# A change to a kernel

A Trainium2 kernel in raw Bass. Each change is traced through the code before it is run; then its result is given, and at the end why.

## The inputs

The reference program's inputs, by name, type and shape:

~~~text
L0_attn_hidden_states: float32 [8, 512, 128]
L0_attn_Wq: float32 [128, 128]
L0_attn_Wk: float32 [128, 128]
L0_attn_Wv: float32 [128, 128]
L0_attn_Wo: float32 [128, 128]
L0_ffn_gate_w: float32 [8, 128]
L0_ffn_expert_bias: float32 [8]
L0_ffn_w_up: float32 [8, 176, 128]
L0_ffn_w_down: float32 [8, 128, 176]
L0_ffn_shared_w_up: float32 [176, 128]
L0_ffn_shared_w_down: float32 [128, 176]
~~~

## The kernel

This version passes the check below. Parts that the changes do not touch are left out, as marked.

~~~python
from contextlib import ExitStack
import numpy as np
import concourse.bass as bass
from concourse import mybir
F32 = mybir.dt.float32
BF16 = mybir.dt.bfloat16
U32 = mybir.dt.uint32
ALU = mybir.AluOpType
ACT = mybir.ActivationFunctionType
AX = mybir.AxisListType
P = 128
BATCH, SEQ, DIM = 8, 512, 128
HEADS = 16
HEAD = DIM // HEADS
CHUNKS = SEQ // P
GROUP = 4
GROUPS = HEADS // GROUP
EXPERTS, HID = 8, 176
TAIL = HID - P
TAIL_ROWS = 64
PAIRS = EXPERTS // 2
EPS = 1e-5
PARTS = 3
Q_PART = [0, 0, 0, 1, 2, 1]
K_PART = [2, 1, 0, 0, 0, 1]
SCORE_ROWS = HEAD * len(Q_PART)
MAX_ROWS = 96
NEG_ROW = 96
EXP_ROWS = NEG_ROW + PARTS
LEAD = 7
VCOLS = 32
STACKS = 2 * PARTS
BF16_ONES = float(np.array([0x3F803F80], np.uint32).view(np.float32)[0])
SCALE = float(HEAD) ** 0.5
(UT1, OT, Y, X1T, GATE, SH_TAIL, SH_MAIN, XE0, XE1, XE2, UP0, UP1, UPT0, XE3, UP2, UP3, UPT1,
 UP4, UP5, UPT2, UP6, UP7, UPT3) = range(23)
POST_USES = 24
XE_USE = [XE0, XE1, XE2, XE3]
UP_USE = [(UP0, UP1, UPT0), (UP2, UP3, UPT1), (UP4, UP5, UPT2), (UP6, UP7, UPT3)]
AUX_FIRST, AUX_USES = 5, 9
AUX_BASE = AUX_FIRST + 8 - AUX_USES
AUX_PROJ = [0, 1, 2, 3, 5]
AUX_NEGMAX = {1: 4, 2: 6, 3: 7}
AUX_DOWN = 8
def build_layer(nc, x, x_t, rope, consts, w_qkv, w_o, gate_w, bias, up_main, up_tail, down_main, down_tail,
                sh_up, sh_down, out):
    with ExitStack() as ctx:
        def sb(name, shape, dt=F32):
            return ctx.enter_context(nc.sbuf_tensor(name, shape, dt))
        def psum(name, shape, dt=F32):
            return ctx.enter_context(nc.psum_tensor(name, shape, dt))
        def sem(name):
            return ctx.enter_context(nc.semaphore(name))
        exp_ps = psum("exp_ps", [P, 2, SEQ])
        max_ps = psum("max_ps", [P, 2, SEQ])
        pv_ps = psum("pv_ps", [P, SEQ])
        aux_ps = psum("aux_ps", [P, SEQ])
        post_ps = psum("post_ps", [P, 2, SEQ])
        q_op = sb("q_op", [P, HEADS, SEQ], BF16)
        k_op = sb("k_op", [P, HEADS, SEQ], BF16)
        v_op = sb("v_op", [P, 2, CHUNKS * HEADS, VCOLS])
        probs = sb("probs", [P, 2, GROUP, CHUNKS, SEQ])
        xt = sb("xt", [P, SEQ])
        xtok = sb("xtok", [P, CHUNKS, DIM])
        cos_sin = sb("cos_sin", [P, 2, SEQ])
        turned = sb("turned", [P, 2, 2, SEQ])
# ... lines 67 to 124 left out
        weights_cast = sem("weights_cast")
        ones_set = sem("ones_set")
        k_ones_set = sem("k_ones_set")
        ident_cast = sem("ident_cast")
        xt_loaded = sem("xt_loaded")
        xtok_loaded = sem("xtok_loaded")
        proj_filled = sem("proj_filled")
        negrow_filled = sem("negrow_filled")
        aux_drained = sem("aux_drained")
        rope_done = sem("rope_done")
        part0_done = sem("part0_done")
        remain_done = sem("remain_done")
        part1_done = sem("part1_done")
        part2_done = sem("part2_done")
        stacked = sem("stacked")
        placed = [sem(f"placed{g}") for g in range(GROUPS)]
        max_filled = sem("max_filled")
        max_taken = sem("max_taken")
        negsplit = sem("negsplit")
# ... lines 144 to 165 left out
        ROUTE_STEPS = 7
        def at_least(eng, s, value):
            if isinstance(value, int) and value <= 0:
                return
            eng.wait_ge(s, value)
        def proj_bank(first, k):
            return (exp_ps, max_ps)[k // 2][:, k % 2, :] if first and k < 4 else aux_ps[:, :]
        def down_bank(c):
            return max_ps[:, 0, :] if isinstance(c, int) and c == BATCH - 1 else aux_ps[:, :]
        def negmax_bank(g):
            return (post_ps[:, 1, :] if g == 0 else aux_ps[:, :]).bitcast(BF16)[0:12, 0:SEQ]
        def max_bank(c, first=False):
            return (exp_ps if first and c >= 2 else max_ps)[:, c % 2, :]
        def aux_proj(b, k):
            if isinstance(b, int) and b <= 1:
                return k if b == 0 else AUX_FIRST + AUX_PROJ[k]
            return AUX_USES * b + (AUX_BASE - AUX_USES + AUX_PROJ[k])
        def aux_negmax(b, g, last):
            n = g - 1 if last else AUX_NEGMAX[g]
            return AUX_FIRST + n if isinstance(b, int) and b == 0 else AUX_USES * b + (AUX_BASE + n)
        def aux_down(c):
            if isinstance(c, int) and c >= BATCH - 2:
                return AUX_USES * (BATCH - 1) + (AUX_BASE + GROUPS - 1 + (c - (BATCH - 2)))
            return AUX_USES * c + (AUX_USES + AUX_BASE + AUX_DOWN)
        def post_full(c, n):
            return POST_USES * c + (n + 2)
        def u_half0_full(b):
            return POST_USES * b + 1
        def wait_post_bank(eng, c, n):
            rows = 1 if isinstance(c, int) and c == BATCH - 1 else 2
            at_least(eng, post_drained[n % 2], (13 * c + (n // 2 + 1)) if n % 2 == 0 else (12 * c + (n // 2 + rows)))
        def wait_post_drained(eng, c, n):
            rows = 1 if isinstance(c, int) and c == BATCH - 1 else 2
            eng.wait_ge(post_drained[n % 2],
                        (13 * c + (n // 2 + 2)) if n % 2 == 0 else (12 * c + (n // 2 + rows + 1)))
        def wait_negmax0_drained(eng, b, before=0):
            at_least(eng, post_drained[1], 1 - before if isinstance(b, int) and b == 0 else 12 * b - (10 + before))
        stack_dram = nc.dram_tensor("stack_dram", (2, 2, len(Q_PART), P, SEQ), BF16, kind="Internal").ap()
# ... lines 204 to 206 left out
        def stack_part(queue, b, par, which, n):
            queue.wait_ge((part0_done, part1_done, part2_done)[n], 2 * b + which + 1)
            slots = [slot for slot, part_of in enumerate((Q_PART, K_PART)[which]) if part_of == n]
            apart = slots[1] - slots[0] if len(slots) > 1 else 1
            dst = stack_dram[par, which, slots[0]:slots[-1] + 1:apart].rearrange("t p s -> p t s")
            src = part[:, which, n, :].unsqueeze(1).to_broadcast([P, len(slots), SEQ])
            queue.dma_start(dst, src).then_inc(stacked, 16)
        def place_part(queue, par, which, g):
            heads = slice(GROUP * g, GROUP * g + GROUP)
            rows = stack_dram[par, which].rearrange("t (d h) s -> (t d) h s", h=HEADS)
            queue.dma_start((q_op, k_op)[which][0:SCORE_ROWS, heads, :], rows[:, heads, :]).then_inc(placed[g], 16)
        def place_negmax_row(queue, g, j):
            queue.dma_start(q_op[NEG_ROW:NEG_ROW + PARTS, GROUP * g + j, :],
                            negrow[PARTS * j:PARTS * j + PARTS, g % 2, :]).then_inc(negmax_placed[g % 2], 16)
        block = ctx.enter_context(nc.Block())
        @block.sync
        def _(sp):
            def load_xt(b):
                at_least(sp, proj_filled, 5 * b)
                sp.dma_start(xt[:, :], xt_v[b]).then_inc(xt_loaded, 16)
            def load_xtok(c):
                at_least(sp, stats_done[0], 4 * c)
                sp.dma_start(xtok[:, :, :], x_v[c]).then_inc(xtok_loaded, 16)
            def stack_q_k(b, par):
                if not isinstance(b, int) or b >= 2:
                    sp.wait_ge(placed[GROUPS - 1], 32 * (b - 1))
                for which, n in ((0, 0), (0, 1), (1, 0), (0, 2), (1, 1), (1, 2)):
                    stack_part(sp, b, par, which, n)
            def place(b, par, g):
                if g == 0:
                    sp.wait_ge(stacked, 16 * STACKS * (b + 1))
                at_least(sp, exp_filled, 64 * (b - 1) + 16 * (g + 1))
                for which in range(2):
                    place_part(sp, par, which, g)
            def place_negmax(b, g, last=False):
                if g == 0:
                    wait_negmax0_drained(sp, b)
                else:
                    sp.wait_ge(aux_drained, aux_negmax(b, g, last) + 1)
                for j in range(GROUP):
                    place_negmax_row(sp, g, j)
            def iteration(b, par, first, last):
                if not first:
                    if not last:
                        load_xt(b + 1)
                    load_xtok(b - 1)
                    place(b, par, 3)
                place_negmax(b, 1, last)
                if not last:
                    stack_q_k(b + 1, 1 - par)
                place_negmax(b, 2, last)
                if not last:
                    place(b + 1, 1 - par, 0)
                    place(b + 1, 1 - par, 1)
                place_negmax(b, 3, last)
                if not last:
                    place(b + 1, 1 - par, 2)
                    place_negmax(b + 1, 0)
            load_xt(0)
            sp.dma_start(wqkv_sb[:, 0:2, :], w_qkv[0:2].rearrange("j d o -> d j o")).then_inc(q_w_loaded, 16)
            sp.dma_start(ident[:, :], consts[:, 0:P]).then_inc(tables_loaded, 16)
            sp.dma_start(eid[:, :, :], consts[:, P:P + CHUNKS * EXPERTS].rearrange("p (c e) -> p c e", c=CHUNKS))\
              .then_inc(tables_loaded, 16)
            for n in range(PARTS):
                stack_part(sp, 0, 0, 0, n)
            sp.wait_ge(ones_set, 6)
            sp.wait_ge(stacked, 16 * STACKS)
            place_part(sp, 0, 0, 0)
            sp.wait_ge(k_ones_set, 1)
            for g in range(1, GROUPS):
                place(0, 0, g)
            load_xt(1)
            wait_negmax0_drained(sp, 0)
            for j in range(2):
                place_negmax_row(sp, 0, j)
# ... lines 282 to 286 left out
            load_xtok(BATCH - 1)
            sp.wait_ge(norm_step[1], 4 * BATCH)
            sp.dma_start(out_v[BATCH - 1], y_out[:, :, :]).then_inc(last_stored, 16)
            sp.wait_ge(last_stored, 16)
            sp.wait_ge(stored, 16 * (BATCH - 1))
        @block.tensor
        def _(pe):
            mm = nc.tensor.matmul
            def project(b, first, k):
# ... lines 296 to 304 left out
                if k < 4:
                    mm(proj_bank(first, k), wqkv_sb[:, k, :], xt[:, :], start=True, stop=True).then_inc(proj_filled, 1)
                    return
                for c in range(CHUNKS):
                    last = mm(aux_ps[:, P * c:P * c + P], xt[:, P * c:P * c + P], wqkv_sb[:, 4, :],
                              start=True, stop=True)
                last.then_inc(proj_filled, 1)
            def max_scores(b, h, c, first=False):
                if h % GROUP == 0 and c == 0:
                    pe.wait_ge(placed[h // GROUP], 32 * b + 32)
                at_least(pe, max_taken, 64 * b + (4 * h + c - (3 if first else 1)))
                mm(max_bank(c, first), q_op[0:MAX_ROWS, h, P * c:P * c + P], k_op[0:MAX_ROWS, h, :],
                   start=True, stop=True).then_inc(max_filled, 1)
            def exp_scores(b, h, c):
                if h % GROUP == 0 and c == 0:
                    g = h // GROUP
                    pe.wait_ge(negmax_placed[g % 2], 128 * b + 64 * (g // 2 + 1))
                at_least(pe, probs_ready, 64 * b + (4 * h + c - 1))
                mm(exp_ps[:, c % 2, :], k_op[0:EXP_ROWS, h, P * c:P * c + P], q_op[0:EXP_ROWS, h, :],
                   start=True, stop=True).then_inc(exp_filled, 1)
            def negmax_rows(b, g, last=False):
                pe.wait_ge(negsplit, 16 * b + 4 * (g + 1))
                if g == 0:
                    wait_negmax0_drained(pe, b, before=1)
                else:
                    pe.wait_ge(aux_drained, aux_negmax(b, g, last))
                rows = negmax_bank(g)
                for c in range(CHUNKS):
                    t = nc.tensor.transpose(rows[:, P * c:P * c + P],
                                            negpart[:, g % 2, c].rearrange("p j n -> p (j n)"), ident_bf[:, :])
                t.then_inc(negrow_filled, 1)
            def values(b, par, g, c, half):
                if g < 0:
                    par = 1 - par
                if g == 0 and c == 0 and half == 0:
                    pe.wait_ge(aux_drained, v_drained[0])
                opens, closes = g % 2 == 0 and c == 0, g % 2 == 1 and c == CHUNKS - 1
                if (opens and half == 1) or (closes and half == 0):
# ... lines 343 to 354 left out
            def transposes(dst, src, filled):
                for c in range(CHUNKS):
                    t = nc.tensor.transpose(dst[:, P * c:P * c + P], src(c), ident[:, :])
                t.then_inc(filled, 1)
            def u_half0(b):
                pe.wait_ge(u_ready, 2 * b + 1)
                at_least(pe, post_drained[0], 13 * b)
                transposes(post_ps[:, 0, :], lambda c: u_sb[:, 0, P * c:P * c + P], post_filled)
            def down(c, tokens, parts):
                bank = down_bank(c)
                for part_of in parts:
                    for k in tokens:
                        dst, tok = bank[:, P * k:P * k + P], slice(P * k, P * k + P)
                        if part_of == SHARED:
                            if k == 0:
                                if not (isinstance(c, int) and c == BATCH - 1):
                                    pe.wait_ge(aux_drained, aux_down(c))
                                pe.wait_ge(sh_ready, 2 * c + 2)
                                mm(bank, q_op[64:MAX_ROWS, 0, 0:P], q_op[64:MAX_ROWS, 0, :], start=True, stop=False)
# ... lines 374 to 442 left out
            def misc(b, at, first, last):
                if not last and at in PROJ_AT:
                    project(b + 1, False, PROJ_AT[at])
                if at in NEGMAX_AT:
                    g = NEGMAX_AT[at]
                    if g:
                        negmax_rows(b, g, last)
                    elif not last:
                        negmax_rows(b + 1, 0)
                if not first:
                    for n in POST_AT.get(at, ()):
                        post(b - 1, n)
                if at == U_HALF0_AT:
                    u_half0(b)
                if not first:
                    for tokens, parts in DOWN_AT.get(at, ()):
                        down(b - 1, tokens, parts)
# ... lines 460 to 478 left out
            for k in range(5):
                project(0, True, k)
            pe.wait_ge(aux_drained, 5)
            pe.wait_ge(k_ones_set, 1)
            pe.wait_ge(ones_set, 6)
# ... lines 484 to 508 left out
            down(BATCH - 1, range(CHUNKS), (3,))
        @block.scalar
        def _(act):
            def probabilities(b, s, c):
                act.wait_ge(exp_filled, 64 * b + (4 * s + c + 1))
                g = s // GROUP
                if s % GROUP == 0:
                    at_least(act, pv_done, 16 * b + (4 * (g - 2) + c + 1))
                nc.scalar.activation(probs[:, g % 2, s % GROUP, c, :], exp_ps[:, c % 2, :], ACT.Exp,
                                     scale=SCALE).then_inc(probs_ready, 1)
            def take_v(b, par, first):
                act.wait_ge(proj_filled, 5 * b + 5)
                if first:
                    act.wait_ge(ones_set, 6)
                at_least(act, pv_done, 16 * (b - 1))
                src = aux_ps[:, :].rearrange("p (a w j d) -> p w a j d", w=2, j=GROUP, d=HEAD)
                dst = v_op[:, par, :, :].rearrange("p (a w j) n -> p w a j n", w=2, j=GROUP)
                for w in range(2):
                    off = (HEAD + 1) * w
                    m = nc.scalar.activation(dst[:, w, :, :, off:off + HEAD], src[:, w], ACT.Copy)
                m.then_inc(aux_drained, 1)
            def take_negmax_rows(b, g):
                act.wait_ge(negrow_filled, 4 * b + g + 1)
                at_least(act, negmax_placed[g % 2], 128 * b + 64 * (g // 2))
                done = post_drained[1] if g == 0 else aux_drained
                nc.scalar.activation(negrow[:, g % 2, :], negmax_bank(g), ACT.Copy).then_inc(done, 1)
            def first_part(b, which):
                act.wait_ge(rope_done, 2 * b + which + 1)
                at_least(act, stacked, 16 * STACKS * b)
                nc.scalar.activation(part[:, which, 0, :], roped[:, which, :], ACT.Copy).then_inc(part0_done, 1)
            def second_part(b, which):
                act.wait_ge(remain_done, 2 * b + which + 1)
                nc.scalar.activation(part[:, which, 1, :], remain[:, which, :], ACT.Copy).then_inc(part1_done, 1)
            def take_u(b, half):
                act.wait_ge(pv_done, 16 * b + 8 * (half + 1))
                at_least(act, post_filled, POST_USES * (b - 1) + 1 if half == 0 else POST_USES * b)
                nc.scalar.activation(u_sb[:, half, :], pv_ps[:, :], ACT.Copy).then_inc(u_ready, 1)
            def post(c, n):
                act.wait_ge(post_filled, post_full(c, n))
                bank = post_ps[:, n % 2, :]
                done = post_drained[n % 2]
                if n == OT:
                    nc.scalar.activation(ot_sb[:, :], bank, ACT.Copy).then_inc(done, 1)
                elif n == X1T:
                    nc.scalar.activation(x1t[:, :], bank, ACT.Copy).then_inc(done, 1)
                elif n == GATE:
                    at_least(act, route_step, ROUTE_STEPS * c)
# ... lines 556 to 561 left out
                elif n in XE_USE:
                    pair = XE_USE.index(n)
                    nc.scalar.activation(xet[:, 2 * pair:2 * pair + 2, :].rearrange("p e s -> p (e s)"),
                                         bank.bitcast(BF16), ACT.Copy).then_inc(done, 1)
                else:
                    pair = [n in uses for uses in UP_USE].index(True)
                    kind = UP_USE[pair].index(n)
                    if kind == 0:
                        at_least(act, hid_ready, 4 * c + max(pair - 1, 0))
                    nc.scalar.activation(relu_bf[:, pair % 2, kind, :], bank, ACT.Relu).then_inc(done, 1)
            def square_shared(c):
                wait_post_drained(act, c, SH_TAIL)
                wait_post_drained(act, c, SH_MAIN)
                nc.scalar.activation(sh_hid[:, 0, :], sh_relu[:, 0, :], ACT.Square).then_inc(sh_ready, 1)
                nc.scalar.activation(sh_hid[:, 1, 0:SEQ // 2], sh_relu[:, 1, 0:SEQ // 2], ACT.Square).then_inc(sh_ready, 1)
            def misc(b, par, at, first, last):
                if at == TAKE_U_AT[0]:
                    take_u(b, 0)
                if at == TAKE_U_AT[1] and not first:
                    take_u(b - 1, 1)
                if not last:
                    if PROJ_AT.get(at) == 4:
                        take_v(b + 1, 1 - par, False)
                    if at in FIRST_PART_AT:
                        first_part(b + 1, FIRST_PART_AT.index(at))
                    if at in SECOND_PART_AT:
                        second_part(b + 1, SECOND_PART_AT.index(at))
                if at in NEGMAX_AT:
                    g = NEGMAX_AT[at]
                    if g:
                        take_negmax_rows(b, g)
                    elif not last:
                        take_negmax_rows(b + 1, 0)
                if not first:
                    for n in POST_AT.get(at, ()):
                        if n in ACT_POST:
                            post(b - 1, n)
                    if at == SHARED_AT:
                        square_shared(b - 1)
            def iteration(b, par, first, last):
                for s in range(HEADS):
                    for c in range(CHUNKS):
                        probabilities(b, s, c)
                        misc(b, par, (s, c), first, last)
            act.dma_start(wqkv_sb[:, 2:5, :], w_qkv[2:5].rearrange("j d o -> d j o")).then_inc(kv_w_loaded, 16)
            act.dma_start(cos_sin[:, :, :], rope.rearrange("j d s -> d j s")).then_inc(tables_loaded, 16)
            first_part(0, 0)
            first_part(0, 1)
# ... lines 610 to 643 left out
        def _(dve):
            def wait_alone(s, value):
                dve.wait_ge(s, value)
                nc.vector.memset(carrier[:, :], 0.0)
            def row_max(b, h, c, first=False):
                dve.wait_ge(max_filled, 64 * b + (4 * h + c + 1))
                j = h % GROUP
                nc.vector.tensor_reduce(negmax[:, (h // GROUP) % 2, c, j:j + 1], max_bank(c, first),
                                        AX.X, ALU.max, negate=True).then_inc(max_taken, 1)
            def split_negmax(b, g, k):
# ... lines 654 to 656 left out
                if k == 0:
                    dve.wait_ge(max_taken, 64 * b + 16 * (g + 1))
                    at_least(dve, negrow_filled, 4 * b + (g - 1))
                    nc.vector.tensor_copy(dst[0], m).then_inc(negsplit, 1)
                    return
                dve.wait_ge(negsplit, 16 * b + 4 * g + k)
                if k == 1:
                    nc.vector.tensor_tensor(r, m, dst[0], ALU.subtract).then_inc(negsplit, 1)
                elif k == 2:
                    nc.vector.tensor_copy(dst[1], r).then_inc(negsplit, 1)
                else:
                    nc.vector.tensor_tensor(dst[2], r, dst[1], ALU.subtract).then_inc(negsplit, 1)
            def turn(b, k, first=False):
                dve.wait_ge(proj_filled, 5 * b + k + 1)
                at_least(dve, part2_done, 2 * b)
                nc.vector.tensor_tensor(turned[:, k // 2, k % 2, :], proj_bank(first, k), cos_sin[:, k % 2, :],
                                        ALU.mult).then_inc(aux_drained, 1)
            def denominators(c, half):
                dve.wait_ge(post_filled, post_full(c, UT1) if half else u_half0_full(c))
                v = post_ps[:, 0, :].rearrange("p (a n) -> p a n", n=VCOLS)
                nc.vector.reciprocal(recip[:, half], v[:, :, HEAD:2 * HEAD + 2:HEAD + 1]).then_inc(recip_done, 1)
            def normalise_o(c, half):
                v = post_ps[:, 0, :].rearrange("p (a n) -> p a n", n=VCOLS)
                dve.wait_ge(recip_done, 2 * c + half + 1)
                at_least(dve, post_filled, POST_USES * c)
                for w in range(2):
                    lo = (HEAD + 1) * w
                    src = v[:, :, lo:lo + HEAD].rearrange("p (k j) d -> p k j d", j=GROUP)
                    r = recip[:, half, :, w:w + 1].rearrange("p (k j) o -> p k j o", j=GROUP)
                    first_head = HEAD * (2 * GROUP * half + GROUP * w)
                    dst = o_sb[:, :, first_head:first_head + GROUP * HEAD].rearrange("p k (j d) -> p k j d", j=GROUP)
                    m = nc.vector.tensor_tensor(dst, src, r.to_broadcast([P, CHUNKS, GROUP, HEAD]), ALU.mult)
                m.then_inc(post_drained[0], 1)
            def residual(c, which):
# ... lines 691 to 699 left out
                nc.vector.tensor_tensor(res[:, which].rearrange("p c d -> p (c d)"), bank,
                                        other[:, :, :].rearrange("p c d -> p (c d)"), ALU.add)\
                  .then_inc((post_drained[Y % 2], aux_drained)[which], 1)
            def statistics(c, which, chunks=range(CHUNKS)):
                if chunks[0] == 0:
                    if which == 0:
                        wait_post_drained(dve, c, Y)
                    else:
                        dve.wait_ge(aux_drained, aux_down(c) + 1)
                for k in chunks:
                    nc.vector.bn_stats(stats[:, which, k, :], res[:, which, k, :]).then_inc(stats_done[which], 1)
            def mean_and_variance(c, which):
                wait_alone(stats_done[which], 4 * c + 4)
                for k in range(CHUNKS):
                    nc.vector.bn_aggr(mv[:, which, k, :], stats[:, which, k, :]).then_inc(aggr_done[which], 1)
            def route(c, k):
                base = ROUTE_STEPS * c
                if k == 0:
                    wait_post_drained(dve, c, GATE)
                    nc.vector.tensor_scalar(gden[:, :, :], gexp[:, :, :], 1.0, None, ALU.add).then_inc(route_step, 1)
                elif k == 1:
                    dve.wait_ge(route_step, base + 1)
# ... lines 722 to 751 left out
            def take_xet(c, n):
                dve.wait_ge(post_filled, post_full(c, n))
                pair = XE_USE.index(n)
                nc.vector.tensor_copy(xet[:, 2 * pair:2 * pair + 2, :].rearrange("p e s -> p (e s)"),
                                      post_ps[:, n % 2, :].bitcast(BF16)).then_inc(post_drained[n % 2], 1)
            def square_hidden(c, pair):
                for n in UP_USE[pair][1:]:
                    wait_post_drained(dve, c, n)
                src = relu_bf[:, pair % 2].rearrange("p k s -> p (k s)")
                nc.vector.tensor_tensor(hid[:, pair].rearrange("p k s -> p (k s)"), src, src, ALU.mult)\
                  .then_inc(hid_ready, 1)
            def centre_and_scale(which):
# ... lines 764 to 773 left out
                nc.vector.tensor_tensor((x1, y_out)[which][:, :, :], res[:, which],
                                        rstd[:, which, :].unsqueeze(2).to_broadcast([P, CHUNKS, DIM]), ALU.mult)\
                  .then_inc(norm_step[which], 2)
            def scale_second_experts():
                c = BATCH - 1
                dve.wait_ge(gated_ready, BATCH)
                dve.wait_ge(norm_step[0], 4 * BATCH)
                for pair in range(PAIRS):
                    dve.wait_ge(post_filled, post_full(c, XE_USE[pair - 2]) if pair >= 2 else POST_USES * c)
                    e = 2 * pair + 1
                    nc.vector.tensor_tensor(xe[:, pair % 2, 1], x1[:, :, :],
                                            gated[:, :, e:e + 1].to_broadcast([P, CHUNKS, DIM]), ALU.mult)\
                      .then_inc(xe_ready_dve, 1)
            def misc(b, at, first, last):
                s, c = at
                if not last and PROJ_AT.get(at, 4) < 4:
                    turn(b + 1, PROJ_AT[at])
                k = CHUNKS * (s % GROUP) + c - (CHUNKS - 1)
                g = (s - s % GROUP + LEAD) // GROUP
                if 0 <= k < 4:
                    if g < GROUPS:
                        split_negmax(b, g, k)
                    elif not last:
                        split_negmax(b + 1, 0, k)
                if not first:
                    if at == UT1_AT[0]:
                        denominators(b - 1, 1)
                    if at == UT1_AT[1]:
                        normalise_o(b - 1, 1)
                    for which in range(2):
                        if at == RESIDUAL_AT[which]:
                            residual(b - 1, which)
                        for part_of in range(2):
                            if at == STATS_AT[which][part_of]:
                                statistics(b - 1, which, range(2 * part_of, 2 * part_of + 2))
                        if at == AGGR_AT[which]:
                            mean_and_variance(b - 1, which)
                    for n in POST_AT.get(at, ()):
                        if n in DVE_POST:
                            take_xet(b - 1, n)
                    for k in ROUTE_AT.get(at, ()):
                        route(b - 1, k)
                    if at in SQUARE_AT:
                        square_hidden(b - 1, SQUARE_AT.index(at))
                if at == U_HALF0_AT:
                    denominators(b, 0)
                    normalise_o(b, 0)
            def iteration(b, first, last):
                for s in range(HEADS):
                    for c in range(CHUNKS):
                        hm = s + LEAD
                        if hm < HEADS:
                            row_max(b, hm, c)
                        elif not last:
                            row_max(b + 1, hm - HEADS, c)
                        misc(b, (s, c), first, last)
            nc.vector.memset(k_op[:, :, :].rearrange("p h s -> p (h s)").bitcast(F32), BF16_ONES)\
              .then_inc(k_ones_set, 1)
            dve.wait_ge(tables_loaded, 48)
            nc.vector.tensor_copy(ident_bf[:, :], ident[:, :]).then_inc(ident_cast, 1)
            for which in range(2):
                turn(0, 2 * which, True)
                turn(0, 2 * which + 1, True)
                dve.wait_ge(aux_drained, 2 * which + 2)
                nc.vector.tensor_tensor(roped[:, which, :], turned[:, which, 0, :], turned[:, which, 1, :], ALU.add)\
                  .then_inc(rope_done, 1)
            for which in range(2):
                dve.wait_ge(part0_done, which + 1)
                dve.wait_ge(rope_done, which + 1)
                nc.vector.tensor_tensor(remain[:, which, :], roped[:, which, :], part[:, which, 0, :], ALU.subtract)\
                  .then_inc(remain_done, 1)
            for which in range(2):
                dve.wait_ge(part1_done, which + 1)
                dve.wait_ge(remain_done, which + 1)
                nc.vector.tensor_tensor(part[:, which, 2, :], remain[:, which, :], part[:, which, 1, :], ALU.subtract)\
                  .then_inc(part2_done, 1)
            for h in range(LEAD):
                for c in range(CHUNKS):
# ... lines 852 to 861 left out
            def finish(which):
                residual(BATCH - 1, which)
                statistics(BATCH - 1, which)
                mean_and_variance(BATCH - 1, which)
                centre_and_scale(which)
# ... lines 867 to 875 left out
                    for k in range(ROUTE_STEPS + 1):
                        route(BATCH - 1, k)
                    scale_second_experts()
                for pair in range(PAIRS):
                    if n == UP_USE[pair][2]:
                        square_hidden(BATCH - 1, pair)
            finish(1)
        @block.gpsimd
        def _(pool):
            def rope_sum(b, which):
                pool.wait_ge(aux_drained, rope_ready[which])
                nc.gpsimd.tensor_tensor(roped[:, which, :], turned[:, which, 0, :], turned[:, which, 1, :], ALU.add)\
                  .then_inc(rope_done, 1)
            def remainder(b, which):
                pool.wait_ge(part0_done, 2 * b + which + 1)
                pool.wait_ge(rope_done, 2 * b + which + 1)
                nc.gpsimd.tensor_tensor(remain[:, which, :], roped[:, which, :], part[:, which, 0, :], ALU.subtract)\
                  .then_inc(remain_done, 1)
            def third_part(b, which):
                pool.wait_ge(part1_done, 2 * b + which + 1)
                pool.wait_ge(remain_done, 2 * b + which + 1)
                nc.gpsimd.tensor_tensor(part[:, which, 2, :], remain[:, which, :], part[:, which, 1, :], ALU.subtract)\
                  .then_inc(part2_done, 1)
            rope_ready = [0, 0]
            def split_q_k(b):
                for which in range(2):
                    rope_ready[which] = aux_proj(b, 2 * which + 1) + 1
                rope_sum(b, 0)
                remainder(b, 0)
                rope_sum(b, 1)
                third_part(b, 0)
                remainder(b, 1)
                third_part(b, 1)
            def normalise(c, which, last=False):
                step, base = norm_step[which], 4 * c
                pool.wait_ge(aggr_done[which], 4 * c + 4)
                if not last:
                    nc.gpsimd.tensor_tensor(res[:, which], res[:, which],
                                            mv[:, which, :, 0:1].to_broadcast([P, CHUNKS, DIM]), ALU.subtract)\
                      .then_inc(step, 1)
                    base = base + 1
                nc.gpsimd.tensor_scalar(veps[:, which, :], mv[:, which, :, 1], EPS, 1.0, ALU.add, ALU.mult)\
                  .then_inc(step, 1)
                pool.wait_ge(step, base + 1)
                nc.gpsimd.tensor_tensor(rstd[:, which, :], veps[:, which, :], half_neg[:, :], ALU.pow).then_inc(step, 1)
                if last:
                    return
                pool.wait_ge(step, base + 2)
                if which == 0:
                    at_least(pool, post_filled, POST_USES * c)
                    at_least(pool, stats_done[1], 4 * c)
                else:
                    at_least(pool, stored, 16 * c)
                nc.gpsimd.tensor_tensor((x1, y_out)[which][:, :, :], res[:, which],
                                        rstd[:, which, :].unsqueeze(2).to_broadcast([P, CHUNKS, DIM]), ALU.mult)\
                  .then_inc(step, 1)
            def scale_tokens(c, step=1):
                pool.wait_ge(gated_ready, c + 1)
                pool.wait_ge(norm_step[0], 4 * c + 4)
                for e in range(0, EXPERTS, step):
                    pair = e // 2
                    if e % 2 == 0:
                        at_least(pool, post_filled,
                                 post_full(c, XE_USE[pair - 2]) if pair >= 2 else POST_USES * c)
                    nc.gpsimd.tensor_tensor(xe[:, pair % 2, e % 2], x1[:, :, :],
                                            gated[:, :, e:e + 1].to_broadcast([P, CHUNKS, DIM]), ALU.mult)\
                      .then_inc(xe_ready, 1)
            def finish(c):
                normalise(c, 1)
                pool.wait_ge(norm_step[1], 4 * c + 4)
                pool.dma_start(out_v[c], y_out[:, :, :]).then_inc(stored, 16)
            def iteration(b, first, last):
                if not last:
                    split_q_k(b + 1)
                if not first:
                    normalise(b - 1, 0)
                    scale_tokens(b - 1)
                    finish(b - 1)
            nc.gpsimd.memset(v_op[:, :, :, :], 0.0).then_inc(ones_set, 1)
            nc.gpsimd.memset(q_op[:, :, :].rearrange("p h s -> p (h s)").bitcast(F32), 0.0).then_inc(ones_set, 1)
            nc.gpsimd.memset(dnt_f[:, :, :], 0.0).then_inc(ones_set, 1)
            nc.gpsimd.memset(half_neg[:, :], -0.5).then_inc(ones_set, 1)
            nc.gpsimd.memset(shdn_sb[:, 1:3, :], 0.0).then_inc(ones_set, 1)
            pool.wait_ge(ones_set, 1)
            v = v_op[:, :, :, :].rearrange("p t (a w j) n -> p t w a j n", w=2, j=GROUP)
            for t in range(2):
                for w in range(2):
                    col = HEAD + (HEAD + 1) * w
                    m = nc.gpsimd.memset(v[:, t, w, :, :, col:col + 1], 1.0)
            m.then_inc(ones_set, 1)
            iteration(0, True, False)
            pool.wait_ge(post_w_loaded, 16 * 12)
            for dst, src in ((upm, upm_f), (upt, upt_f), (dnm, dnm_f), (dnt, dnt_f)):
                nc.gpsimd.tensor_copy(dst[:, :, :], src[:, :, :]).then_inc(weights_cast, 1)
            with pool.Fori(1, BATCH - 2, 2) as i:
                for u in range(2):
                    iteration(i + u, False, False)
            iteration(BATCH - 1, False, True)
            normalise(BATCH - 1, 0, last=True)
            scale_tokens(BATCH - 1, step=2)
            normalise(BATCH - 1, 1, last=True)
PROJ_AT = {(0, 1): 0, (0, 3): 1, (1, 1): 2, (1, 3): 3, (3, 2): 4}
FIRST_PART_AT = ((1, 3), (3, 1))
SECOND_PART_AT = ((2, 2), (4, 1))
NEGMAX_AT = {(2, 1): 1, (6, 1): 2, (10, 1): 3, (14, 2): 0}
TAKE_U_AT = ((11, 2), (2, 3))
UT1_AT = ((3, 1), (3, 1))
U_HALF0_AT = (15, 0)
POST_AT = {(3, 1): (UT1,), (3, 3): (OT,), (4, 1): (Y,), (6, 2): (X1T,), (7, 0): (GATE,), (7, 1): (SH_TAIL,),
           (8, 1): (SH_MAIN,), (9, 2): (XE0,), (10, 0): (XE1,), (10, 2): (XE2,), (10, 3): (UP0,), (11, 0): (UP1,),
           (11, 1): (UPT0,), (11, 3): (XE3,), (12, 1): (UP2,), (12, 2): (UP3,), (12, 3): (UPT1,),
           (13, 0): (UP4,), (13, 1): (UP5, UPT2), (13, 3): (UP6, UP7), (14, 1): (UPT3,)}
SHARED = -1
DOWN_AT = {(10, 3): (((0,), (SHARED,)),), (11, 1): (((1,), (SHARED,)),), (11, 3): (((2,), (SHARED,)),),
           (12, 1): (((3,), (SHARED,)),), (12, 3): ((range(4), (0,)),), (14, 1): ((range(4), (1,)),),
           (14, 3): ((range(4), (2,)),), (15, 1): ((range(4), (3,)),)}
RESIDUAL_AT = ((4, 1), (15, 1))
STATS_AT = (((4, 2), (4, 3)), ((15, 2), (15, 2)))
AGGR_AT = ((5, 0), (15, 3))
ROUTE_AT = {(7, 1): (0, 1), (7, 2): (2,), (7, 3): (3,), (8, 0): (4,), (8, 1): (5,), (8, 2): (6, 7)}
SHARED_AT = (9, 0)
SQUARE_AT = ((12, 0), (13, 1), (14, 0), (14, 3))
DVE_POST = (XE1, XE3)
ACT_POST = (OT, X1T, GATE, SH_TAIL, SH_MAIN, XE0, XE2) + sum(UP_USE, ())
def shape_constants():
    f = np.float32
    base = f(10000.0 * (SEQ / 256.0) ** (HEAD / (HEAD - 2)))
    inv_freq = (f(1.0) / base ** (np.arange(0, HEAD, 2, dtype=f) / f(HEAD))).astype(f)
    angle = np.arange(SEQ, dtype=f)[None, :] * np.repeat(np.tile(inv_freq, 2), HEADS)[:, None]
    sign = np.repeat(np.array([-1.0, 1.0], f), HEAD // 2 * HEADS)[:, None]
    rope = np.stack([np.cos(angle), sign * np.sin(angle)]).astype(f)
    numbers = np.tile(np.arange(EXPERTS, dtype=f), (P, CHUNKS))
    return rope, np.concatenate([np.eye(P, dtype=f), numbers], axis=1)
def kernel(**inputs):
    import concourse.bacc as bacc
    from concourse.bass_utils import run_bass_kernel_spmd
    g = {k.removeprefix("L0_"): np.asarray(v) for k, v in inputs.items()}
    x = g["attn_hidden_states"].reshape(BATCH * SEQ, DIM)
    turn = np.concatenate([np.arange(1, HEAD, 2), np.arange(0, HEAD, 2)])
    straight = (np.arange(HEAD)[:, None] + HEAD * np.arange(HEADS)[None, :]).reshape(-1)
    rotated = (turn[:, None] + HEAD * np.arange(HEADS)[None, :]).reshape(-1)
    wq, wk, wv = (g[f"attn_W{n}"] for n in "qkv")
    up, down = g["ffn_w_up"], g["ffn_w_down"]
    up_t = up.transpose(2, 0, 1)
    down_t = down.transpose(0, 2, 1)
    rope, consts = shape_constants()
    arrays = {
        "x": x,
        "x_t": x.T,
        "rope": rope,
        "consts": consts,
        "w_qkv": np.stack([wq[straight].T, wq[rotated].T, wk[straight].T, wk[rotated].T, wv.T]),
        "w_o": g["attn_Wo"].T,
        "gate_w": g["ffn_gate_w"].T,
        "bias": np.broadcast_to(g["ffn_expert_bias"], (P, CHUNKS, EXPERTS)),
        "up_main": up_t[:, :, :P],
        "up_tail": np.pad(up_t[:, :, P:], ((0, 0), (0, 0), (0, TAIL_ROWS - TAIL))),
        "down_main": down_t[:, :P].transpose(1, 0, 2),
        "down_tail": down_t[:, P:].reshape(PAIRS, 2, TAIL, DIM).transpose(2, 1, 0, 3),
# ... lines 1035 to 1039 left out
    for name, a in arrays.items():
        a = np.ascontiguousarray(a)
        sent[f"in_{name}"] = a
        args[name] = nc.dram_tensor(f"in_{name}", a.shape, mybir.dt.from_np(a.dtype), kind="ExternalInput").ap()
    out = nc.dram_tensor("out_y", (BATCH * SEQ, DIM), F32, kind="ExternalOutput").ap()
# ... lines 1045 to 1048 left out
~~~

## The check

Each version is built for the chip and then run in the instruction-level simulator with its race detector on. The run must end, and the outputs must be finite and agree with the reference within bounds. A version can fail by a data race, a semaphore race, a deadlock, NaN or inf, wrong values, a read of memory that it has not written, or a refusal by the build. The simulator fills memory that was never written with NaN and refuses most reads of bytes that still belong to an earlier tile. The race detector takes semaphore waits and drains, with what follows from them, as order. Queue order serves between TensorE's matmuls and transposes, except in the row-tile case below; on another engine it does not order a compute instruction's write after an earlier compute instruction's read, whatever the distance. It also counts as data races, when nothing orders them, two engines on one PSUM bank and 32-partition quadrant, reads included; two matmuls from different row tiles of one tiling mode into one bank and quadrant; and two Pool instructions in which different Q7 cores both read or both write the same 16 partitions, the cores being counted from each operand's start partition. A wait on an engine's compute instruction covers its earlier compute instructions. Most reads of SBUF or PSUM bytes last written under another tensor's name are refused, padding included.

## Change 1, to the kernel above

~~~diff
--- before.py
+++ after.py
@@ -24,6 +24,8 @@
 Q_PART = [0, 0, 0, 1, 2, 1]
 K_PART = [2, 1, 0, 0, 0, 1]
 SCORE_ROWS = HEAD * len(Q_PART)
+TURN = [1, 3, 5, 7, 0, 2, 4, 6]
+ORDER = [0, 1, 3, 7, 6, 4, 2, 5]
 MAX_ROWS = 96
 NEG_ROW = 96
 EXP_ROWS = NEG_ROW + PARTS
@@ -37,11 +39,13 @@
 POST_USES = 24
 XE_USE = [XE0, XE1, XE2, XE3]
 UP_USE = [(UP0, UP1, UPT0), (UP2, UP3, UPT1), (UP4, UP5, UPT2), (UP6, UP7, UPT3)]
-AUX_FIRST, AUX_USES = 5, 9
-AUX_BASE = AUX_FIRST + 8 - AUX_USES
-AUX_PROJ = [0, 1, 2, 3, 5]
-AUX_NEGMAX = {1: 4, 2: 6, 3: 7}
-AUX_DOWN = 8
+AUX_FIRST, AUX_USES = 5, 7
+AUX_BASE = AUX_FIRST + 6 - AUX_USES
+AUX_PROJ = {0: 0, 2: 1, 4: 3}
+AUX_NEGMAX = {1: 2, 2: 4, 3: 5}
+AUX_DOWN = 6
+PROJ = 3
+PROJ_FIRST = 5
 def build_layer(nc, x, x_t, rope, consts, w_qkv, w_o, gate_w, bias, up_main, up_tail, down_main, down_tail,
                 sh_up, sh_down, out):
     with ExitStack() as ctx:
@@ -131,6 +135,8 @@
         proj_filled = sem("proj_filled")
         negrow_filled = sem("negrow_filled")
         aux_drained = sem("aux_drained")
+        rotated = [sem("q_rotated"), sem("k_rotated")]
+        turned_done = sem("turned_done")
         rope_done = sem("rope_done")
         part0_done = sem("part0_done")
         remain_done = sem("remain_done")
@@ -180,6 +186,10 @@
             if isinstance(b, int) and b <= 1:
                 return k if b == 0 else AUX_FIRST + AUX_PROJ[k]
             return AUX_USES * b + (AUX_BASE - AUX_USES + AUX_PROJ[k])
+        def proj_made(b, k):
+            if isinstance(b, int) and b <= 0:
+                return k + 1 if b == 0 else 0
+            return PROJ * b + (PROJ_FIRST - PROJ + k // 2 + 1)
         def aux_negmax(b, g, last):
             n = g - 1 if last else AUX_NEGMAX[g]
             return AUX_FIRST + n if isinstance(b, int) and b == 0 else AUX_USES * b + (AUX_BASE + n)
@@ -222,7 +232,7 @@
         @block.sync
         def _(sp):
             def load_xt(b):
-                at_least(sp, proj_filled, 5 * b)
+                at_least(sp, proj_filled, proj_made(b - 1, 4))
                 sp.dma_start(xt[:, :], xt_v[b]).then_inc(xt_loaded, 16)
             def load_xtok(c):
                 at_least(sp, stats_done[0], 4 * c)
@@ -238,6 +248,12 @@
                 at_least(sp, exp_filled, 64 * (b - 1) + 16 * (g + 1))
                 for which in range(2):
                     place_part(sp, par, which, g)
+            def rotate(b, which):
+                sp.wait_ge(aux_drained, aux_proj(b, 2 * which) + 1)
+                for block, source, count in ((0, 1, 5), (5, 0, 1), (6, 7, 1), (7, 6, 1)):
+                    sp.dma_start(turned[HEADS * block:HEADS * (block + count), which, 1, :],
+                                 turned[HEADS * source:HEADS * (source + count), which, 0, :])\
+                      .then_inc(rotated[which], 16)
             def place_negmax(b, g, last=False):
                 if g == 0:
                     wait_negmax0_drained(sp, b)
@@ -251,6 +267,9 @@
                         load_xt(b + 1)
                     load_xtok(b - 1)
                     place(b, par, 3)
+                if not last:
+                    rotate(b + 1, 0)
+                    rotate(b + 1, 1)
                 place_negmax(b, 1, last)
                 if not last:
                     stack_q_k(b + 1, 1 - par)
@@ -517,7 +536,7 @@
                 nc.scalar.activation(probs[:, g % 2, s % GROUP, c, :], exp_ps[:, c % 2, :], ACT.Exp,
                                      scale=SCALE).then_inc(probs_ready, 1)
             def take_v(b, par, first):
-                act.wait_ge(proj_filled, 5 * b + 5)
+                act.wait_ge(proj_filled, proj_made(b, 4))
                 if first:
                     act.wait_ge(ones_set, 6)
                 at_least(act, pv_done, 16 * (b - 1))
@@ -527,6 +546,10 @@
                     off = (HEAD + 1) * w
                     m = nc.scalar.activation(dst[:, w, :, :, off:off + HEAD], src[:, w], ACT.Copy)
                 m.then_inc(aux_drained, 1)
+            def take_q_k(b, which):
+                act.wait_ge(proj_filled, proj_made(b, 2 * which))
+                act.wait_ge(part2_done, 2 * b)
+                nc.scalar.activation(turned[:, which, 0, :], aux_ps[:, :], ACT.Copy).then_inc(aux_drained, 1)
             def take_negmax_rows(b, g):
                 act.wait_ge(negrow_filled, 4 * b + g + 1)
                 at_least(act, negmax_placed[g % 2], 128 * b + 64 * (g // 2))
@@ -582,6 +605,8 @@
                 if not last:
                     if PROJ_AT.get(at) == 4:
                         take_v(b + 1, 1 - par, False)
+                    elif at in PROJ_AT:
+                        take_q_k(b + 1, PROJ_AT[at] // 2)
                     if at in FIRST_PART_AT:
                         first_part(b + 1, FIRST_PART_AT.index(at))
                     if at in SECOND_PART_AT:
@@ -666,10 +691,9 @@
                     nc.vector.tensor_copy(dst[1], r).then_inc(negsplit, 1)
                 else:
                     nc.vector.tensor_tensor(dst[2], r, dst[1], ALU.subtract).then_inc(negsplit, 1)
-            def turn(b, k, first=False):
-                dve.wait_ge(proj_filled, 5 * b + k + 1)
-                at_least(dve, part2_done, 2 * b)
-                nc.vector.tensor_tensor(turned[:, k // 2, k % 2, :], proj_bank(first, k), cos_sin[:, k % 2, :],
+            def turn(k):
+                dve.wait_ge(proj_filled, k + 1)
+                nc.vector.tensor_tensor(turned[:, k // 2, k % 2, :], proj_bank(True, k), cos_sin[:, k % 2, :],
                                         ALU.mult).then_inc(aux_drained, 1)
             def denominators(c, half):
                 dve.wait_ge(post_filled, post_full(c, UT1) if half else u_half0_full(c))
@@ -786,8 +810,6 @@
                       .then_inc(xe_ready_dve, 1)
             def misc(b, at, first, last):
                 s, c = at
-                if not last and PROJ_AT.get(at, 4) < 4:
-                    turn(b + 1, PROJ_AT[at])
                 k = CHUNKS * (s % GROUP) + c - (CHUNKS - 1)
                 g = (s - s % GROUP + LEAD) // GROUP
                 if 0 <= k < 4:
@@ -832,8 +854,8 @@
             dve.wait_ge(tables_loaded, 48)
             nc.vector.tensor_copy(ident_bf[:, :], ident[:, :]).then_inc(ident_cast, 1)
             for which in range(2):
-                turn(0, 2 * which, True)
-                turn(0, 2 * which + 1, True)
+                turn(2 * which)
+                turn(2 * which + 1)
                 dve.wait_ge(aux_drained, 2 * which + 2)
                 nc.vector.tensor_tensor(roped[:, which, :], turned[:, which, 0, :], turned[:, which, 1, :], ALU.add)\
                   .then_inc(rope_done, 1)
@@ -882,8 +904,12 @@
             finish(1)
         @block.gpsimd
         def _(pool):
-            def rope_sum(b, which):
-                pool.wait_ge(aux_drained, rope_ready[which])
+            def rotate(b, which):
+                pool.wait_ge(rotated[which], 64 * (b - 1) + 64)
+                for j in range(2):
+                    nc.gpsimd.tensor_tensor(turned[:, which, j, :], turned[:, which, j, :], cos_sin[:, j, :], ALU.mult)\
+                      .then_inc(turned_done, 1)
+                pool.wait_ge(turned_done, 4 * (b - 1) + 2 * (which + 1))
                 nc.gpsimd.tensor_tensor(roped[:, which, :], turned[:, which, 0, :], turned[:, which, 1, :], ALU.add)\
                   .then_inc(rope_done, 1)
             def remainder(b, which):
@@ -896,15 +922,12 @@
                 pool.wait_ge(remain_done, 2 * b + which + 1)
                 nc.gpsimd.tensor_tensor(part[:, which, 2, :], remain[:, which, :], part[:, which, 1, :], ALU.subtract)\
                   .then_inc(part2_done, 1)
-            rope_ready = [0, 0]
             def split_q_k(b):
-                for which in range(2):
-                    rope_ready[which] = aux_proj(b, 2 * which + 1) + 1
-                rope_sum(b, 0)
+                rotate(b, 0)
+                rotate(b, 1)
                 remainder(b, 0)
-                rope_sum(b, 1)
+                remainder(b, 1)
                 third_part(b, 0)
-                remainder(b, 1)
                 third_part(b, 1)
             def normalise(c, which, last=False):
                 step, base = norm_step[which], 4 * c
@@ -974,9 +997,9 @@
             normalise(BATCH - 1, 0, last=True)
             scale_tokens(BATCH - 1, step=2)
             normalise(BATCH - 1, 1, last=True)
-PROJ_AT = {(0, 1): 0, (0, 3): 1, (1, 1): 2, (1, 3): 3, (3, 2): 4}
-FIRST_PART_AT = ((1, 3), (3, 1))
-SECOND_PART_AT = ((2, 2), (4, 1))
+PROJ_AT = {(0, 1): 0, (1, 1): 2, (3, 2): 4}
+FIRST_PART_AT = ((2, 2), (3, 1))
+SECOND_PART_AT = ((3, 3), (4, 1))
 NEGMAX_AT = {(2, 1): 1, (6, 1): 2, (10, 1): 3, (14, 2): 0}
 TAKE_U_AT = ((11, 2), (2, 3))
 UT1_AT = ((3, 1), (3, 1))
@@ -1001,8 +1024,8 @@
     f = np.float32
     base = f(10000.0 * (SEQ / 256.0) ** (HEAD / (HEAD - 2)))
     inv_freq = (f(1.0) / base ** (np.arange(0, HEAD, 2, dtype=f) / f(HEAD))).astype(f)
-    angle = np.arange(SEQ, dtype=f)[None, :] * np.repeat(np.tile(inv_freq, 2), HEADS)[:, None]
-    sign = np.repeat(np.array([-1.0, 1.0], f), HEAD // 2 * HEADS)[:, None]
+    angle = np.arange(SEQ, dtype=f)[None, :] * np.repeat(np.tile(inv_freq, 2)[ORDER], HEADS)[:, None]
+    sign = np.repeat(np.repeat(np.array([-1.0, 1.0], f), HEAD // 2)[ORDER], HEADS)[:, None]
     rope = np.stack([np.cos(angle), sign * np.sin(angle)]).astype(f)
     numbers = np.tile(np.arange(EXPERTS, dtype=f), (P, CHUNKS))
     return rope, np.concatenate([np.eye(P, dtype=f), numbers], axis=1)
@@ -1011,9 +1034,8 @@
     from concourse.bass_utils import run_bass_kernel_spmd
     g = {k.removeprefix("L0_"): np.asarray(v) for k, v in inputs.items()}
     x = g["attn_hidden_states"].reshape(BATCH * SEQ, DIM)
-    turn = np.concatenate([np.arange(1, HEAD, 2), np.arange(0, HEAD, 2)])
-    straight = (np.arange(HEAD)[:, None] + HEAD * np.arange(HEADS)[None, :]).reshape(-1)
-    rotated = (turn[:, None] + HEAD * np.arange(HEADS)[None, :]).reshape(-1)
+    straight = (np.array(ORDER)[:, None] + HEAD * np.arange(HEADS)[None, :]).reshape(-1)
+    rotated = (np.array([TURN[d] for d in ORDER])[:, None] + HEAD * np.arange(HEADS)[None, :]).reshape(-1)
     wq, wk, wv = (g[f"attn_W{n}"] for n in "qkv")
     up, down = g["ffn_w_up"], g["ffn_w_down"]
     up_t = up.transpose(2, 0, 1)
~~~

### Trace

1. Hunks in order.
 - Constants: TURN and ORDER are added. AUX_USES goes 9→7 and AUX_BASE becomes 5+6-7=4. AUX_PROJ, AUX_NEGMAX and AUX_DOWN are renumbered; PROJ and PROJ_FIRST are new.
 - Semaphores: `rotated[0..1]` and `turned_done`.
 - `proj_made` replaces `5 * b`.
 - SP: new `rotate`, four SBUF-to-SBUF DMAs per `which`, placed before `place_negmax(b, 1)`.
 - ACT: `take_q_k` copies `aux_ps` to `turned[:, which, 0]`.
 - DVE: `turn` is left only in the prologue.
 - Pool: `rotate` multiplies `turned` in place and adds; `split_q_k` is reordered.
 - Tables: PROJ_AT loses k=1 and 3; FIRST_PART_AT and SECOND_PART_AT move later.
 - Host: rope rows and weight rows are ordered by ORDER.

2. Do the DMAs move the right blocks? Position p holds dimension ORDER[p] and needs TURN[ORDER[p]]. p0: TURN[0]=1, position 1. p1: TURN[1]=3, position 2. p2: TURN[3]=7, position 3. p3: TURN[7]=6, position 4. p4: TURN[6]=4, position 5. p5: TURN[4]=0, position 0. p6: TURN[2]=5, position 7. p7: TURN[5]=2, position 6. The tuples (0,1,5),(5,0,1),(6,7,1),(7,6,1) say exactly this, and cover 5+1+1+1 = 8 blocks of 16 partitions, all 128. `inv_freq` and `sign` are indexed by the same ORDER, and batch 0's `rotated` weights use TURN[d] for d in ORDER. q and k share the order, so each score sums the same terms.

3. `proj_filled`: batch 0 gives 5, later batches 3. `proj_made(1, 0)`=3+2+1=6, `(1,2)`=7, `(1,4)`=8; `(2,0)`=9. `load_xt(0)` gets 0 and is skipped, `load_xt(1)` gets 5, `load_xt(2)` 8, and in the loop 3b+5. All agree with the fills.

4. `aux_drained`: iteration 0 uses the bank in the order proj0 (0,1), proj2 (1,1), negmax1 (2,1), proj4 (3,2), negmax2 (6,1), negmax3 (10,1): offsets 0,1,2,3,4,5 on base 5. Iteration 1 starts at 11; `AUX_USES*1+AUX_BASE`=11, and `aux_proj(2,0)`=14+4-7=11. Its down has offset 6, value 17, and iteration 2 starts at 18. Last iteration: base 7*7+4=53, negmax at 53..55, `aux_down(6)`=49+4+3=56. The counts close. `AUX_PROJ` as a dict is only indexed by 0, 2, 4 in printed code. The waits in `project` (partly left out) and the setting of `v_drained` are not printed; `aux_proj` gives them values consistent with the new numbering if they use it.

5. Can ACT overwrite `turned` early? `take_q_k(b)` waits `part2_done` ≥ 2b. For b=1 that is the DVE prologue's two increments, later than its rope adds. For b=2 it is 4, met by `third_part(1, 1)` on Pool, later than Pool's in-place products and its add. Pool had itself waited `rotated`, so the DMA reads are covered too.

6. DMA edges. SP waits `aux_drained` ≥ `aux_proj(b, 2*which)+1`: for batch 1 these are 6 and 7, produced by `take_q_k(1,0)` and `(1,1)`. Could another increment meet 6? Only the drain of the bank that PE filled for proj0 comes sixth, provided PE waits before each fill, whose line is left out. The write to `turned[..., 1, :]` inherits step 5's order through ACT. Pool waits `rotated[which]` ≥ 64(b-1)+64, the full total of four DMAs at 16; the next batch's four start only after Pool has finished. The Trainium skill (DMA: Bandwidth & Descriptors) warns that only the full count means landed when DMAs share a semaphore; the full sum of four is demanded here, so no partial count passes.

7. Pool hazards. The two products touch different j. `turned_done` waits: b=1 2 then 4, b=2 6 then 8, matching four increments per batch. The add therefore follows its producers by semaphore. All operands start at partition 0 and lie in SBUF, so each Q7 core keeps its own 16 partitions. `roped` for b is written after `third_part(b-1)` through `part2_done`→ACT→`aux_drained`→SP→`rotated`; this also protects `remain` from the same-engine write after read. The new order remainder 0, remainder 1, third 0, third 1 keeps each instruction's own two waits.

8. Waits lost with DVE's `turn` in the loop: `proj_filled` and `part2_done`. Did any DVE write rely on them? `negmax` and the residue r are covered by the `negsplit` chain. `recip` is covered by `post_drained[0]`→PE→`post_filled`. `hid` is covered by `wait_post_drained`. `stats` and `mv` depend on `residual`, left out in part, whose reuse of `res` needs Pool's `norm_step`. `part2_done` of batch b precedes Pool's normalise in that iteration, so it did not supply that order. Routing buffers: `take_xet` waits on PE, which follows `xe`, which follows `gated_ready`. Nothing printed leans on `turn`.

9. Pool lost its direct `aux_drained` wait on DVE. `x1` reuse has `post_filled` and `stats_done[1]`; `res` has `aggr_done`; `rstd` has `norm_step`. These stand alone.

10. Deadlock? In iteration b SP runs load_xt, load_xtok, place 3 (needs exp_filled 64b, all of iteration b-1), then the rotates, which need ACT at (0,1) and (1,1). Up to (1,1) ACT needs negmax group 0 placed (done at the end of b-1) and PE's projection, whose `xt` load precedes. ACT then blocks at (2,2) on `rope_done`, which needs Pool after the rotates; Pool's previous iteration ended on `aggr_done[1]` at (15,3). `place_negmax(b, 1)` comes after both rotates, is fed at (2,1), and is needed only from head 4. `stack_q_k` follows `part2_done`, with first parts at (2,2),(3,1) and second parts at (3,3),(4,1), before SP is needed for group 2 at head 8. No cycle.

11. PSUM: `take_q_k` reads `aux_ps` fp32 after `proj_filled`; the other drainers of that bank are separated by PE's `aux_drained` waits. `block` as a loop name inside `rotate` is local and does not disturb the `@block` decorators.

12. Weighing: no fault was found. The riskiest new access is the DMA-written `turned[:, which, 1, :]` read by Pool, closed by `pool.wait_ge(rotated[which], 64 * (b - 1) + 64)`, with its reuse closed by `act.wait_ge(part2_done, 2 * b)`. The remaining risk is in the unprinted lines of `project`, `values` and `residual`. The forecast is a pass.

Verdict before the run: it passes the check (chance of passing: 87 in 100).

### Result

The version passed the check.

## Why change 1 passed

A near version failed with a semaphore race:

~~~text
SemaphoreRace: Pool (I-6412) waits for semaphore $113 rotated >= 64, which can be met by SP (I-78) (incremented it to 16), SP (I-79) (incremented it to 32), SP (I-80) (incremented it to 48), SP (I-81) (incremented it to 64) and also by SP (I-79) (incremented it to 32), SP (I-80) (incremented it to 48), SP (I-81) (incremented it to 64), SP (I-83) (incremented it to 80): on hardware the wait may pass after either.
~~~

From that version to this one:

~~~diff
--- before.py
+++ after.py
@@ -136,5 +136,5 @@
         negrow_filled = sem("negrow_filled")
         aux_drained = sem("aux_drained")
-        rotated = sem("rotated")
+        rotated = [sem("q_rotated"), sem("k_rotated")]
         turned_done = sem("turned_done")
         rope_done = sem("rope_done")
@@ -253,5 +253,6 @@
                 for block, source, count in ((0, 1, 5), (5, 0, 1), (6, 7, 1), (7, 6, 1)):
                     sp.dma_start(turned[HEADS * block:HEADS * (block + count), which, 1, :],
-                                 turned[HEADS * source:HEADS * (source + count), which, 0, :]).then_inc(rotated, 16)
+                                 turned[HEADS * source:HEADS * (source + count), which, 0, :])\
+                      .then_inc(rotated[which], 16)
             def place_negmax(b, g, last=False):
                 if g == 0:
@@ -905,5 +906,5 @@
         def _(pool):
             def rotate(b, which):
-                pool.wait_ge(rotated, 128 * (b - 1) + 64 * (which + 1))
+                pool.wait_ge(rotated[which], 64 * (b - 1) + 64)
                 for j in range(2):
                     nc.gpsimd.tensor_tensor(turned[:, which, j, :], turned[:, which, j, :], cos_sin[:, j, :], ALU.mult)\
~~~

The easiest place to break was Pool's wait for the rotated copies. SP's `rotate(b + 1, 0)` and `rotate(b + 1, 1)` issue four DMAs each. The only wait between the two groups is on `aux_drained` (7 for batch 1; the wait for 6 comes before the q group), which orders nothing against the q copies landing.

The near version counted both groups on one `rotated`. Its message names `rotated >= 64` met by I-78 to I-81, or by I-79, I-80, I-81 and I-83. The latter set omits I-78; likely I-78 to I-81 are the q copies and I-83 is the first k copy. Pool could then multiply `turned[:, 0, 1, :]` with a q block still missing.

With `.then_inc(rotated[which], 16)` and `pool.wait_ge(rotated[which], 64 * (b - 1) + 64)`, batch 1 needs 64 = 4 × 16 on a semaphore that no copy of the other group raises. The next batch's copies cannot fill in: `act.wait_ge(part2_done, 2 * b)` in `take_q_k` holds `aux_drained`, and so SP, until Pool has finished the previous batch.

The message supplies the deciding rule: a wait must not be reachable with the help of an increment that it did not count and that is ordered neither after the wait nor after the increments it counted. The Trainium skill's DMA page gives the chip-side reason, since DMAs sharing a semaphore can fill each other's count. The near version's effect on a chip was not run.

The trace in hindsight. The forecast was right. Step 6 decided it: batch 1 waits on 6 and 7, and each `rotated[which]` must collect all four copies' 64. Step 5 closed reuse by the next batch through `part2_done`. The trace never asked what happens while q and k copies are in flight together, which is exactly the near version's failure; its text closes that case only by using the per-`which` total.

Recounting gives 6, 7, 8 for `proj_made`, 11, 17, 18, 53 and 56 for `aux_drained`, and 2, 4, 6, 8 for `turned_done`.

Steps 4, 6 and 8 rested partly on left-out lines of `project`, `values` and `residual`. The pass settles those doubts for the checker, not for the chip.

To carry over. When a change adds groups of DMAs whose consumers wait for each group separately, check whether a later group can be in flight before an earlier group's wait is met. If it can, a shared semaphore's threshold can be reached with an earlier copy missing, so look for a separate semaphore per group and an order before its reuse.
